# A change to a kernel

A Trainium2 kernel in raw Bass. Each change is traced through the code before it is run; then its result is given, and at the end why.

## The inputs

From the reference program:

~~~python
kernel_name = 'mk_gnn_ffn_d1_gnn_r8_a1a64c'
~~~

The reference program's inputs, by name, type and shape:

~~~text
x: float32 [12500, 256]
src: int32 [212500]
dst: int32 [212500]
edge_attr_32: float32 [212500, 32]
L0_gnn_W_down: float32 [64, 256]
L0_gnn_b_down: float32 [64]
L0_gnn_W_time: float32 [64, 32]
L0_gnn_b_time: float32 [64]
L0_gnn_W_fusion: float32 [64, 128]
L0_gnn_b_fusion: float32 [64]
L0_gnn_W_up: float32 [256, 64]
L0_gnn_b_up: float32 [256]
L0_ffn_sW1: float32 [256, 256]
L0_ffn_sb1: float32 [256]
L0_ffn_sW2: float32 [256, 128]
L0_ffn_sb2: float32 [128]
L0_ffn_sW3: float32 [128, 256]
L0_ffn_sb3: float32 [256]
L0_ffn_eW1: float32 [4, 256, 128]
L0_ffn_eb1: float32 [4, 128]
L0_ffn_eW2: float32 [4, 128, 64]
L0_ffn_eb2: float32 [4, 64]
L0_ffn_eW3: float32 [4, 64, 256]
L0_ffn_eb3: float32 [4, 256]
L0_ffn_gW: float32 [256, 4]
L0_ffn_gb: float32 [4]
~~~

## The kernel

This version passes the check below. Parts that the changes do not touch are left out, as marked.

~~~python
from contextlib import ExitStack
import concourse.bass as bass
import numpy as np
from concourse import mybir
P = 128
class Steps:
    def __init__(self):
        self.value_of = {}
        self.counts = {}
        self.queues = {}
    def engine(self, name, own_sem):
        queue = []
        self.queues[name] = queue
        def do(emit, needs=(), mark=None, sem=None):
            at = own_sem if sem is None else sem
            by = 1 if sem is None else 16
# ... lines 17 to 23 left out
    def emit(self, name, engine):
        seen = {}
        for needs, emit, sem, by in self.queues[name]:
            for need in needs:
                at, value = self.value_of[need]
                if seen.get(at, 0) < value:
                    engine.wait_ge(at, value)
                    seen[at] = value
            ins = emit(engine)
            if sem is not None:
                ins.then_inc(sem, by)
def weight_columns(d, a, ed, sh1, sh2, e, h1, h2, out):
    k = d // P
    return {
        "wd": (P, (k, a)), "wt": (ed + 1, (a,)), "wf_node": (a, (a,)), "wf_time": (a, (a,)), "wu": (a + 1, (d,)),
        "w1": (P, (k, sh1)), "w2": (P, (k, sh2)), "w3": (P, (out,)), "we1": (P, (e, k, h1)), "we2": (P, (e, h2)),
        "we3": (P, (e // 2, out)), "b3": (e + 1, (out,)), "wg": (P, (k, e)), "bg": (1, (e,)),
        "b_d": (a, (1,)), "b_f": (a, (1,)), "b_1": (P, (k,)), "b_2": (P, (1,)), "b_e1": (P, (e,)), "b_e2": (P, (e // 2,)),
    }
def gnn_ffn(nc, x, src_t, attr_t, weights, dims, out):
    f32, bf16, i32 = mybir.dt.float32, mybir.dt.bfloat16, mybir.dt.int32
    ALU, ACT, AX = mybir.AluOpType, mybir.ActivationFunctionType, mybir.AxisListType
    N, D = x.shape
    ET = src_t.shape[1]
    D, A, ED, SH1, SH2, E_, H1, H2, OUT = dims
    NT = -(-N // P)
    TG = 5
    EG = ET // TG
    assert TG * NT <= 512 and ET % TG == 0
    LG = 3
    NL = -(-EG // LG)
# ... lines 55 to 64 stand in the diff
    TN = 4
    NG = -(-NT // TN)
    K = D // P
    assert (A, D, H1, H2, E_, SH1, SH2, OUT) == (64, 256, 128, 64, 4, 256, 128, 256)
# ... lines 69 to 75 stand in the diff
            return ctx.enter_context(nc.sbuf_tensor(name, shape, dt))
        def sem(name):
            return ctx.enter_context(nc.semaphore(name))
        s_pe, s_dve, s_act, s_pool = sem("s_pe"), sem("s_dve"), sem("s_act"), sem("s_pool")
        s_w, s_src, s_zero_tail, s_zero_ends = sem("s_w"), sem("s_src"), sem("s_zero_tail"), sem("s_zero_ends")
# ... lines 81 to 86 stand in the diff
        s_xln_in = [sem(f"s_xln_in{i}") for i in range(2)]
        s_out = [sem(f"s_out{i}") for i in range(2)]
        w_all = sb("w_all", list(weights.shape), f32)
        views, at = {}, 0
        for name, (used, shape) in weight_columns(*dims).items():
            free = int(np.prod(shape))
            v = w_all[0:used, at:at + free]
            at += free
            if len(shape) > 1:
# ... lines 96 to 98 left out
        wd, wf_node, wf_time = views["wd"], views["wf_node"], views["wf_time"]
# ... lines 100 to 105 left out
        b_d, b_f, b_1, b_2 = views["b_d"], views["b_f"], views["b_1"], views["b_2"]
        b_e1, b_e2 = views["b_e1"], views["b_e2"]
        iota_row = sb("iota_row", [P, P], f32)
        iota_col = sb("iota_col", [P, 1], f32)
        iota_bf = sb("iota_bf", [P, P], bf16)
        iota_wide = sb("iota_wide", [P, P, CL * R], bf16)
        ident = sb("ident", [P, P], f32)
        before = sb("before", [P, P], bf16)
        notbefore = sb("notbefore", [P, P], bf16)
        ones_bf = sb("ones_bf", [P, P], bf16)
        ones = sb("ones", [P, P], f32)
        eps_col = sb("eps_col", [P, 1], f32)
# ... lines 118 to 126 stand in the diff
            free = int(np.prod(shape))
            words = free if dt != bf16 else (free + 1) // 2
            a = arena[0:partitions, top[0]:top[0] + words]
            top[0] += words
            assert top[0] <= ARENA, top[0]
            if dt != f32:
                a = a.bitcast(dt)[:, 0:free]
            if len(shape) == 1:
                return a
            names = "abcd"[:len(shape)]
            return a.rearrange(f"p ({' '.join(names)}) -> p {' '.join(names)}",
                               **dict(zip(names[1:], shape[1:])))
        src_i = carve([ET], i32)
        hi = carve([ET], bf16)
        lo = carve([ET], bf16)
        thr = carve([NT], f32)
        ge_count = carve([NT + 1], f32)
        tot = carve([NT + 1], f32)
        n_i = carve([NT], i32)
        c_i = carve([NT], i32)
        n_chunks = carve([NT], f32)
        end_chunk = carve([NT], f32)
        first_chunk = carve([NT], f32)
        last_chunk = carve([NT], f32)
        zeros_row = carve([NT], f32)
# ... lines 152 to 170 stand in the diff
        xn_a = carve([TN, D], f32)
# ... lines 172 to 193 stand in the diff
        x1 = [carve([TN, D], f32) for _ in range(2)]
        xn = carve([TN, D], f32)
        stat = carve([TN, 6], f32)
        mv = carve([TN, 2], f32)
        var_eps = carve([TN], f32)
        minus_half = carve([TN], f32)
        rs = carve([TN], f32)
        yt = carve([K, TN * P], f32)
        h1 = carve([K, TN * P], f32)
# ... lines 203 to 208 left out
        ge = carve([TN, E_], f32)
        sel1 = carve([TN, E_], f32)
        sel2 = carve([TN, E_], f32)
        sc = carve([TN, E_], f32)
        m1 = carve([TN], f32)
        m2 = carve([TN], f32)
        mt = carve([TN], f32)
        wa = carve([TN], f32)
        wb = carve([TN], f32)
        w5 = carve([TN, E_ + 1], f32)
# ... lines 219 to 224 stand in the diff
        pe = steps.engine("pe", s_pe)
        dve = steps.engine("dve", s_dve)
        act = steps.engine("act", s_act)
        pool = steps.engine("pool", s_pool)
        def b3d(a, n, m):
            return a.unsqueeze(2).to_broadcast([a.shape[0], n, m])
        def b3r(a, n, m):
            return a.unsqueeze(1).to_broadcast([a.shape[0], n, m])
        sp(lambda e: e.dma_start(src_i, src_t), mark="src", sem=s_src)
        sp(lambda e: e.dma_start(w_all[:], weights), mark="weights", sem=s_w)
        def load_attr(n):
            first, m = n * LG, min(LG, EG - n * LG)
            needs = [("feat", (n - NA) * LG + LG - 1)] if n >= NA else ["attr_ones"]
            sp(lambda e: e.dma_start(attr[n % NA][0:ED, 0:m * TG * P],
                                     attr_t[:, first * TG * P:(first + m) * TG * P]),
               needs, ("attr", n), s_attr[n % NA])
        dve(lambda e: e.memset(sums_all[:], 0.0), mark="zeros")
        for a in attr:
            dve(lambda e, a=a: e.memset(a[ED:ED + 1, :], 1.0), mark=("attr_ones_", id(a)))
        dve(lambda e: e.memset(ones_bf[:], 1.0), mark="attr_ones")
# ... lines 245 to 252 stand in the diff
                              allow_small_or_imprecise_dtypes=True))
        pool(lambda e: e.iota(iota_bf[:], pattern=[[1, P]], base=0, channel_multiplier=0,
                              allow_small_or_imprecise_dtypes=True))
        pool(lambda e: e.iota(iota_col[:], pattern=[[0, 1]], base=0, channel_multiplier=1,
# ... lines 257 to 332 stand in the diff
            return [("scattered", g - NP)] if g >= NP else []
        def bucket_onehot(g):
            dve(lambda e: e.tensor_tensor(onehot[g % 2], b3r(iota_bf[:, 0:NT], TG, NT), b3d(hi[:, g * TG:(g + 1) * TG], TG, NT), ALU.is_equal),
                [("counted", g - 2)] if g >= 2 else ["hi"], ("onehot", g))
        def features(g):
# ... lines 338 to 346 stand in the diff
                   (), ("places", g) if i == TG - 2 else None)
            dve(lambda e: e.tensor_tensor(picked, places3, hot_g, ALU.mult), [("places", g)] + ([("pos", g - 1)] if g else []), ("picked", g))
            def reduce_places(e):
                with nc.allow_low_precision(reason="one whole number below 2^24 and zeros: exact"):
                    return e.tensor_reduce(pos[g % NP], picked, AX.X, ALU.add)
            dve(reduce_places, [("picked", g)] + free(g), ("pos", g))
        def count_group(g):
            hot_g = onehot[g % 2]
            pe(lambda e: e.matmul(places, notbefore[:], hot_g.rearrange("p j b -> p (j b)"), start=False, stop=True, skip_group_check=True), [("picked", g)])
            for i in range(1, TG):
                pe(lambda e, i=i: e.matmul(places3[:, 0:i, :], ones_bf[:], b3r(hot_g[:, i, :], i, NT), start=False, stop=True, skip_group_check=True),
                   (), ("counted", g) if i == TG - 1 else None)
        def part_high(g):
            q = pay[g % NP]
            act(lambda e: e.activation(q[:, :, 0:A], feat_ps(g), ACT.Relu), [("feat", g)] + free(g), ("high", g))
            act(lambda e: e.activation(q[:, :, LO], lo[:, g * TG:(g + 1) * TG], ACT.Copy), ["lo"], ("lo", g))
            dve(lambda e: e.scalar_tensor_tensor(rest[g % 2], feat_ps(g), 0.0, q[:, :, 0:A], ALU.max, ALU.subtract),
                [("high", g)] + ([("low", g - 2)] if g >= 2 else []), ("rest", g))
        def part_mid(g):
            act(lambda e: e.activation(pay[g % NP][:, :, MID:MID + A], rest[g % 2], ACT.Copy), [("rest", g)], ("mid", g))
        def part_low(g):
            q = pay[g % NP]
            dve(lambda e: e.tensor_tensor(q[:, :, LOW:LOW + A], rest[g % 2], q[:, :, MID:MID + A], ALU.subtract),
# ... lines 370 to 380 stand in the diff
        BEHIND = max(lag for lag, _ in edge_stages)
        def node_first(a):
            n, w = nt[a], nt[a] * P
# ... lines 384 to 390 stand in the diff
                    sp(lambda e: e.dma_start(xg[0:rows[a][-1], full, :], xb[full * P:, :]), needs, ("x_part", a), s_x[a % 2])
                steps.value_of[("x", a)] = steps.value_of[("x_part" if full < n else "x_full", a)]
            def stats():
                for t in range(n):
                    dve(lambda e, t=t: e.bn_stats(stat_a[:, t, :], xg[:, t, :]), [("x", a)], ("stat_a", a, t))
                for t in range(n):
                    dve(lambda e, t=t: e.bn_aggr(mv_a[:, t, :], stat_a[:, t, :]), [("stat_a", a, t)] + ([("xn_a", a - 1)] if a else []), ("mv_a", a, t))
            def root():
                act(lambda e: e.activation(sd_a[:, 0:n], mv_a[:, 0:n, 1], ACT.Sqrt, bias=eps_col[:]), [("mv_a", a, n - 1)], ("sd_a", a))
            def normed():
                dve(lambda e: e.reciprocal(rs_a[:, 0:n], sd_a[:, 0:n]), [("sd_a", a)], ("rs_a", a))
                for t in range(n):
                    dve(lambda e, t=t: e.tensor_scalar(xn_a[:, t, :], xg[:, t, :], mv_a[:, t, 0:1], rs_a[:, t:t + 1], ALU.subtract, ALU.mult),
                        [("rs_a", a)] + ([("xt_ps", a - 1), ("xs_a", a - 1)] if a else []), ("xn_a", a) if t == n - 1 else None)
                dve(lambda e: e.tensor_tensor(xs_a[:, 0:n, :], xg[:, 0:n, :], xn_a[:, 0:n, :], ALU.add),
                    [("xn_a", a)] + ([("x_ln", a - 1)] if a else []), ("xs_a", a))
                sp(lambda e: e.dma_start(x_ln[a * P:(a + 1) * P, 0:n * D], xs_a[:, 0:n, :].rearrange("p t d -> p (t d)")),
                   [("xs_a", a)], ("x_ln", a), s_xln[a % 2])
            def transposes():
                for k in range(K):
                    for t in range(n):
                        pe(lambda e, k=k, t=t: e.transpose(bank[3 + k][:, t * P:(t + 1) * P], xn_a[:, t, k * P:(k + 1) * P], ident[:]),
                           [("xn_a", a)] + ([("xt_a", a - 1)] if a else []), ("xt_ps", a) if (k, t) == (K - 1, n - 1) else None)
            def evacuate():
                for k in range(K):
                    act(lambda e, k=k: e.activation(xt_a[:, k, 0:w], bank[3 + k][:, 0:w], ACT.Copy),
                        [("xt_ps", a)], ("xt_a", a) if k == K - 1 else None)
# ... lines 418 to 437 stand in the diff
                    stage(g - lag)
            if g % LG == 0 and g and g // LG + NA - 1 < NL:
# ... lines 440 to 488 stand in the diff
        dve(lambda e: e.memset(fused[A:A + 1, :], 1.0), mark="fused_one")
        def half(i, t):
            return bank[i[t // 2]][:, (t % 2) * D:(t % 2 + 1) * D]
        def prev(name, g, back=1):
# ... lines 493 to 499 stand in the diff
            dve(lambda e: e.tensor_scalar(cnt[:, 0:n], s3[:, :, A], 1.0, None, ALU.max), [summed], ("cnt", g))
            dve(lambda e: e.reciprocal(rcnt[:, 0:n], cnt[:, 0:n]), [("cnt", g)], ("rcnt", g))
            dve(lambda e: e.tensor_tensor(ntf[:, 0:n, :], s3[:, :, 0:A], b3d(rcnt[:, 0:n], n, A), ALU.mult),
                [("rcnt", g)] + prev("ntf_ps", g), ("ntf", g))
        def light_mean_t(g):
            n = nt[g]
            for t in range(n):
                pe(lambda e, t=t: e.transpose(bank[BS][0:A, t * P:(t + 1) * P], ntf[:, t, :], ident[:]),
                   [("ntf", g)] + prev("pre", g), ("ntf_ps", g) if t == n - 1 else None)
            act(lambda e: e.activation(ntf_t[:, 0:n * P], bank[BS][0:A, 0:n * P], ACT.Copy), [("ntf_ps", g)], ("ntf_t", g))
# ... lines 510 to 517 stand in the diff
            xq = x1[g % 2]
            for t in range(n):
                pe(lambda e, t=t: e.matmul(half(BX, t), fused[:, t * P:(t + 1) * P], wu, start=True, stop=True),
                   [("fused", g), "fused_one"] + prev("yt", g), ("up", g) if t == n - 1 else None)
            for t in range(0, n, 2):
                m = min(2, n - t)
                dve(lambda e, t=t, m=m: e.tensor_tensor(xq[:, t:t + m, :].rearrange("p t d -> p (t d)"), xs[g % 2][:, t:t + m, :].rearrange("p t d -> p (t d)"),
                                                        bank[BX[t // 2]][:, 0:m * D], ALU.add),
                    [("up", g), ("xs", g)] + prev("o", g, 2), ("x1", g) if t + 2 >= n else ("x1a", g))
            for t in range(n):
                dve(lambda e, t=t: e.bn_stats(stat[:, t, :], xq[:, t, :]), [("x1", g)], ("stat", g, t))
            for t in range(n):
                dve(lambda e, t=t: e.bn_aggr(mv[:, t, :], stat[:, t, :]), [("stat", g, t)] + prev("xn", g), ("mv", g, t))
            dve(lambda e: e.tensor_scalar(var_eps[:, 0:n], mv[:, 0:n, 1], EPS, None, ALU.add), [("mv", g, n - 1)], ("var_eps", g))
            pool(lambda e: e.tensor_tensor(rs[:, 0:n], var_eps[:, 0:n], minus_half[:, 0:n], ALU.pow), [("var_eps", g), "minus_half"] + prev("xn", g), ("rs", g))
            for t in range(n):
                dve(lambda e, t=t: e.tensor_scalar(xn[:, t, :], xq[:, t, :], mv[:, t, 0:1], rs[:, t:t + 1], ALU.subtract, ALU.mult),
                    [("rs", g)] + prev("y_ps", g), ("xn", g) if t == n - 1 else None)
        def light_y_t(g):
            n = nt[g]
            for k in range(K):
                for t in range(n):
                    pe(lambda e, k=k, t=t: e.transpose(bank[BX[k]][:, t * P:(t + 1) * P], xn[:, t, k * P:(k + 1) * P], ident[:]),
# ... lines 541 to 543 left out
        def light_gate(g):
            n = nt[g]
            gp = bank[BG][:, 0:n * E_]
            for t in range(n):
                at = gp[:, t * E_:(t + 1) * E_]
# ... lines 549 to 556 left out
        def light_top2(g):
            n = nt[g]
            last = [("ge", g)]
            at = [0]
# ... lines 561 to 640 left out
        def finish(g):
# ... lines 642 to 648 left out
            r0 = g * TN * P
# ... lines 650 to 674 left out
        def wait_outputs(e):
            for g in range(max(0, NG - 2), NG):
                at, value = steps.value_of[("stored", g)]
                e.wait_ge(at, value)
        with nc.Block() as block:
            @block.sync
            def _(e):
# ... lines 682 to 684 left out
            def _(e):
                steps.emit("pe", e)
            @block.vector
            def _(e):
                steps.emit("dve", e)
            @block.scalar
            def _(e):
                steps.emit("act", e)
            @block.gpsimd
            def _(e):
                steps.emit("pool", e)
def kernel(**inputs):
# ... lines 697 to 707 left out
    attr = np.zeros((ed, tiles * P), np.float32)
# ... lines 709 to 713 left out
    e, _, h1 = ew1.shape
    h2 = ew2.shape[2]
    parts = {
# ... lines 717 to 729 left out
    weights = np.zeros((P, sum(int(np.prod(shape)) for _, shape in columns.values())), np.float32)
    at = 0
# ... lines 732 to 738 left out
    for name, v in given:
        v = np.ascontiguousarray(v)
        arrays[f"in_{name}"] = v
        args.append(nc.dram_tensor(f"in_{name}", v.shape, mybir.dt.from_np(v.dtype), kind="ExternalInput").ap())
    args.append(nc.dram_tensor("out_rows", (n, d), mybir.dt.float32, kind="ExternalOutput").ap())
    gnn_ffn(nc, *args[:-1], dims, args[-1])
    return run_bass_kernel_spmd(nc, [arrays], core_ids=[0]).results[0]["out_rows"]
~~~

## The check

Each version is built for the chip and then run in the instruction-level simulator with its race detector on. The run must end, and the outputs must be finite and agree with the reference within bounds. A version can fail by a data race, a semaphore race, a deadlock, NaN or inf, wrong values, a read of memory that it has not written, or a refusal by the build. The simulator fills memory that was never written with NaN and refuses most reads of bytes that still belong to an earlier tile.

## Change 1, to the kernel above

~~~diff
--- before.py
+++ after.py
@@ -55,10 +55,18 @@
     R = 2
     CH = R * P
     SH = CH.bit_length() - 1
-    NCH = ET * P // CH + NT
     CL = 8
-    NCL = -(-NCH // CL)
-    NCH = NCL * CL
+    SHARES = (45, 35, 20)
+    cuts = [0]
+    for share in SHARES[:-1]:
+        cuts.append(cuts[-1] + max(LG, EG * share // 100 // LG * LG))
+    cuts.append(EG)
+    parts = [(cuts[k], cuts[k + 1]) for k in range(len(SHARES))]
+    part_of = [k for k, (g0, g1) in enumerate(parts) for _ in range(g0, g1)]
+    loads = [-(-((g1 - g0) * TG * P // CH + NT) // CL) for g0, g1 in parts]
+    n_ch = [n * CL for n in loads]
+    offs_at = [sum(n_ch[:k]) for k in range(len(parts))]
+    PT = max(g1 - g0 for g0, g1 in parts) * TG
     ONE, MID, LOW, LO, ROW = A, A + 1, 2 * A + 1, 3 * A + 1, 3 * A + 2
     SW = A + 1
     Z = 64
@@ -69,7 +77,8 @@
     EPS = 1e-5
     nt = [min(TN, NT - TN * g) for g in range(NG)]
     rows = [[min(P, N - (TN * g + t) * P) for t in range(nt[g])] for g in range(NG)]
-    table = nc.dram_tensor("table", (NCH * CH, ROW), bf16, kind="Internal").ap()
+    tables = [nc.dram_tensor(f"table{k}", (n * CH, ROW), bf16, kind="Internal").ap() for k, n in enumerate(n_ch)]
+    fused_dram = nc.dram_tensor("fused_node", (NG * A, TN * P), f32, kind="Internal").ap()
     x_ln = nc.dram_tensor("x_ln", (NG * P, TN * D), f32, kind="Internal").ap()
     with ExitStack() as ctx:
         def sb(name, shape, dt):
@@ -81,6 +90,8 @@
         NA, NP, NTB = 3, 6, 3
         s_attr = [sem(f"s_attr{i}") for i in range(NA)]
         s_scatter = [sem(f"s_scatter{i}") for i in range(NP)]
+        s_fused = [sem(f"s_fused{i}") for i in range(2)]
+        s_fused_in = [sem(f"s_fused_in{i}") for i in range(2)]
         s_table = [sem(f"s_table{i}") for i in range(NTB)]
         s_x = [sem(f"s_x{i}") for i in range(2)]
         s_xln = [sem(f"s_xln{i}") for i in range(2)]
@@ -118,9 +129,8 @@
         first_rank = sb("first_rank", [P, E_], f32)
         sums_all = sb("sums", [P, max(NT * SW, Z * ROW // 2)], f32)
         sums = sums_all[:, 0:NT * SW]
-        fused_node = sb("fused_node", [A, NG * TN * P], f32)
-        offs = sb("offs", [1, NCH], i32)
-        ARENA = 26500
+        offs = sb("offs", [1, sum(n_ch)], i32)
+        ARENA = 39000
         arena = sb("arena", [P, ARENA], f32)
         top = [0]
         def carve(shape, dt, partitions=P):
@@ -152,19 +162,23 @@
         base = carve([NT], f32)
         chunk_col = carve([2], f32)
         zero_idx = carve([CH // Z], i32)
-        iota_chunk = carve([NCH], f32)
-        started = carve([NCH], bf16)
+        iota_chunk = carve([max(n_ch)], f32)
+        started = carve([max(n_ch)], bf16)
         attr = [carve([LG * TG * P], f32, ED + 1) for _ in range(NA)]
         pay = [carve([TG, ROW], bf16) for _ in range(NP)]
         pos = [carve([TG], i32) for _ in range(NP)]
         onehot = [carve([TG, NT], bf16) for _ in range(2)]
         picked = carve([TG, NT], f32)
         rest = [carve([TG, A], f32) for _ in range(2)]
+        tab = [carve([CL, R, ROW], bf16) for _ in range(NTB)]
+        hot = [carve([P, CL * R], bf16) for _ in range(2)]
+        tab_lo = [carve([CL, R], bf16) for _ in range(2)]
+        sums_odd = carve([NT * SW], f32)
+        junk_v = [carve([PT], bf16) for _ in range(3)]
+        junk_a = [carve([PT], bf16) for _ in range(3)]
         shared_from = top[0]
         hi_i = carve([ET], i32)
         lo_i = carve([ET], i32)
-        junk_v = [carve([ET], bf16) for _ in range(3)]
-        junk_a = [carve([ET], bf16) for _ in range(3)]
         used_0 = top[0]
         top[0] = shared_from
         xa = [carve([TN, D], f32) for _ in range(2)]
@@ -172,22 +186,18 @@
         xs_a = carve([TN, D], f32)
         xt_a = carve([K, TN * P], f32)
         nf_a = carve([TN * P], f32, A)
+        fused_a = [carve([TN * P], f32, A) for _ in range(2)]
         stat_a = carve([TN, 6], f32)
         mv_a = carve([TN, 2], f32)
         sd_a = carve([TN], f32)
         rs_a = carve([TN], f32)
         used_1 = max(top[0], used_0)
         top[0] = 0
-        tab = [carve([CL, R, ROW], bf16) for _ in range(NTB)]
-        hot = [carve([P, CL * R], bf16) for _ in range(2)]
-        tab_lo = [carve([CL, R], bf16) for _ in range(2)]
-        sums_odd = carve([NT * SW], f32)
-        used_2 = top[0]
-        top[0] = 0
         cnt = carve([TN], f32)
         rcnt = carve([TN], f32)
         ntf = carve([TN, A], f32)
         ntf_t = carve([TN * P], f32, A)
+        fused_in = [carve([TN * P], f32, A) for _ in range(2)]
         pre = carve([TN * P], f32, A)
         fused = carve([TN * P], f32, A + 1)
         xs = [carve([TN, D], f32) for _ in range(2)]
@@ -219,6 +229,7 @@
         w_wide = carve([TN, E_ // 2, 2 * H2], f32)
         w5_t = carve([TN * P], f32, E_ + 1)
         o = [carve([TN, D], f32) for _ in range(2)]
+        assert max(used_1, top[0]) <= ARENA, (used_1, top[0])
         bank = [ctx.enter_context(nc.psum_tensor(f"bank{i}", [P, 512], f32)) for i in range(8)]
         steps = Steps()
         sp = steps.engine("sp", None)
@@ -245,8 +256,8 @@
         dve(lambda e: e.memset(ones[:], 1.0))
         dve(lambda e: e.memset(eps_col[:], EPS))
         dve(lambda e: e.memset(zeros_row, 0.0))
-        dve(lambda e: e.memset(ge_count[:, 0:1], float(ET)))
         dve(lambda e: e.memset(ge_count[:, NT:NT + 1], 0.0))
+        dve(lambda e: e.memset(sums_odd, 0.0))
         for q in pay:
             dve(lambda e, q=q: e.memset(q[:, :, ONE:ONE + 1], 1.0))
         pool(lambda e: e.iota(iota_row[:], pattern=[[1, P]], base=0, channel_multiplier=0,
@@ -257,76 +268,89 @@
                               allow_small_or_imprecise_dtypes=True))
         pool(lambda e: e.iota(first_rank[:], pattern=[[-1, E_]], base=E_, channel_multiplier=0,
                               allow_small_or_imprecise_dtypes=True))
-        pool(lambda e: e.iota(iota_chunk, pattern=[[1, NCH]], base=0, channel_multiplier=0,
+        pool(lambda e: e.iota(iota_chunk, pattern=[[1, max(n_ch)]], base=0, channel_multiplier=0,
                               allow_small_or_imprecise_dtypes=True), mark="iota")
         dve(lambda e: e.tensor_scalar(thr, iota_row[:, 0:NT], -1.0, 0.5, ALU.mult, ALU.add), ["iota"], "thr")
         dve(lambda e: e.tensor_copy(iota_wide[:], b3d(iota_bf[:], P, CL * R)))
         dve(lambda e: e.tensor_scalar(before[:], iota_row[:], iota_col[:, 0:1], None, ALU.is_gt))
         dve(lambda e: e.tensor_scalar(notbefore[:], iota_row[:], iota_col[:, 0:1], None, ALU.is_le))
         dve(lambda e: e.tensor_scalar(ident[:], iota_row[:], iota_col[:, 0:1], None, ALU.is_equal), mark="const")
-        tail = ET * P
         zsrc = sums_all[:].bitcast(bf16)
-        for n, r0 in enumerate(range(tail, NCH * CH, P * Z)):
-            m = min(P * Z, NCH * CH - r0)
-            q, left = m // Z, m % Z
-            for c0, cn, w in ((r0, q, Z), (r0 + q * Z, 1, left)):
-                if cn and w:
-                    sp(lambda e, c0=c0, cn=cn, w=w: e.dma_start(
-                        table[c0:c0 + cn * w, :].rearrange("(p r) c -> p (r c)", r=w), zsrc[0:cn, 0:w * ROW]),
-                       ["zeros"], ("tail", c0), s_zero_tail)
-                    steps.value_of["tail"] = steps.value_of[("tail", c0)]
+        for k, (g0, g1) in enumerate(parts):
+            for r0 in range((g1 - g0) * TG * P, n_ch[k] * CH, P * Z):
+                m = min(P * Z, n_ch[k] * CH - r0)
+                q, left = m // Z, m % Z
+                for c0, cn, w in ((r0, q, Z), (r0 + q * Z, 1, left)):
+                    if cn and w:
+                        sp(lambda e, k=k, c0=c0, cn=cn, w=w: e.dma_start(
+                            tables[k][c0:c0 + cn * w, :].rearrange("(p r) c -> p (r c)", r=w), zsrc[0:cn, 0:w * ROW]),
+                           ["zeros"], ("tail", k, c0), s_zero_tail)
+                        steps.value_of["tail"] = steps.value_of[("tail", k, c0)]
         for n in range(min(NA, NL)):
             load_attr(n)
         dve(lambda e: e.tensor_scalar(hi_i, src_i, 7, None, ALU.arith_shift_right), ["src"], "hi_i")
         dve(lambda e: e.tensor_copy(hi, hi_i), ["hi_i"], "hi")
-        split = 1 + (NT - 1) * 55 // 100
-        for c in range(1, split):
-            act(lambda e, c=c: e.activation(junk_a[c % 3], hi, ACT.Sign, bias=thr[:, c:c + 1], accum_out=ge_count[:, c:c + 1]),
-                ["hi", "thr"] + ([("sign", c - 3)] if c > 3 else []), ("sign", c))
-        for c in range(split, NT):
-            dve(lambda e, c=c: e.tensor_scalar(junk_v[c % 3], hi, float(c), None, ALU.is_ge, ALU.add, accum_out=ge_count[:, c:c + 1]),
-                ["hi"] + ([("ge", c - 3)] if c >= split + 3 else []), ("ge", c))
         dve(lambda e: e.tensor_scalar(lo_i, src_i, 127, None, ALU.bitwise_and), (), "lo_i")
         dve(lambda e: e.tensor_copy(lo, lo_i), ["lo_i"], "lo")
-        dve(lambda e: e.tensor_scalar(ge_count[:, 1:split], ge_count[:, 1:split], float(ET), 0.5, ALU.add, ALU.mult),
-            [("sign", split - 1)], "ge_count")
-        pe(lambda e: e.matmul(bank[1][:, 0:NT + 1], ones[:], ge_count, start=True, stop=True), ["ge_count", ("ge", NT - 1), "const"], "tot_ps")
-        dve(lambda e: e.tensor_copy(tot, bank[1][:, 0:NT + 1]), ["tot_ps"], "tot")
-        dve(lambda e: e.tensor_tensor(n_i, tot[:, 0:NT], tot[:, 1:NT + 1], ALU.subtract), ["tot"], "n_i")
-        dve(lambda e: e.tensor_scalar(c_i, n_i, SH, None, ALU.arith_shift_right), ["n_i"], "c_i")
-        dve(lambda e: e.tensor_scalar(n_chunks, c_i, 1.0, None, ALU.add), ["c_i"], "n_chunks")
-        dve(lambda e: e.tensor_tensor_scan(end_chunk, n_chunks, zeros_row, 0.0, ALU.add, ALU.add), ["n_chunks"], "end_chunk")
-        dve(lambda e: e.tensor_tensor(first_chunk, end_chunk, n_chunks, ALU.subtract), ["end_chunk"], "first_chunk")
-        dve(lambda e: e.tensor_scalar(last_chunk, end_chunk, -1.0, None, ALU.add), (), "last_chunk")
-        dve(lambda e: e.tensor_scalar(base, first_chunk, float(CH), None, ALU.mult), ["first_chunk"], "base")
-        pe(lambda e: e.matmul(bank[1][0:NT, 128:129], first_chunk[0:1, :], ones[0:1, 0:1], start=True, stop=True),
-           ["first_chunk", "tot"])
-        pe(lambda e: e.matmul(bank[1][0:NT, 129:130], last_chunk[0:1, :], ones[0:1, 0:1], start=True, stop=True),
-           ["last_chunk"], "chunk_ps")
-        dve(lambda e: e.tensor_copy(chunk_col[0:NT, :], bank[1][0:NT, 128:130]), ["chunk_ps"], "chunk_col")
-        for r in range(CH // Z):
-            dve(lambda e, r=r: e.tensor_scalar(zero_idx[0:NT, r:r + 1], chunk_col[0:NT, 1:2], float(CH // Z), float(r), ALU.mult, ALU.add),
-                ["chunk_col"], ("zero_idx", r))
-        zrows = table.rearrange("(n r) c -> n (r c)", r=Z)
-        for r in range(CH // Z):
-            pool(lambda e, r=r: e.indirect_dma_start(
-                out=zrows, out_offset=bass.IndirectOffsetOnAxis(ap=zero_idx[0:NT, r:r + 1], axis=0),
-                in_=zsrc[0:NT, 0:Z * ROW], in_offset=None, bounds_check=NCH * CH // Z - 1, oob_is_err=False),
-                 [("zero_idx", r), "tail"], ("ends", r), s_zero_ends)
-        ends = ("ends", CH // Z - 1)
-        dve(lambda e: e.tensor_scalar(started[0:NT, :], iota_chunk[0:NT, :], chunk_col[0:NT, 0:1], None, ALU.is_ge),
-            ["chunk_col"], "started")
-        for n, c0 in enumerate(range(0, NCH, 512)):
-            w = min(512, NCH - c0)
-            pe(lambda e, c0=c0, w=w, n=n: e.matmul(bank[2 + n % 2][0:1, 0:w], ones_bf[0:NT, 0:1], started[0:NT, c0:c0 + w], start=True, stop=True),
-               ["started"] + ([("offs", n - 2)] if n >= 2 else []), ("offs_ps", n))
-            dve(lambda e, c0=c0, w=w, n=n: e.tensor_scalar(offs[0:1, c0:c0 + w], bank[2 + n % 2][0:1, 0:w], -1.0, float(SW), ALU.add, ALU.mult),
-                [("offs_ps", n)], ("offs", n))
-        last_offs = ("offs", (NCH - 1) // 512)
+        def tiles_of(k):
+            return hi[:, parts[k][0] * TG:parts[k][1] * TG], (parts[k][1] - parts[k][0]) * TG
+        def sign_count(k, c):
+            h, n = tiles_of(k)
+            act(lambda e: e.activation(junk_a[c % 3][:, 0:n], h, ACT.Sign, bias=thr[:, c:c + 1], accum_out=ge_count[:, c:c + 1]),
+                ["hi", "thr"] + ([("sign", k, c - 3)] if c > 3 else []) + ([("tot_ps", k - 1)] if k else []), ("sign", k, c))
+        def compare_count(k, c, first):
+            h, n = tiles_of(k)
+            dve(lambda e: e.tensor_scalar(junk_v[c % 3][:, 0:n], h, float(c), None, ALU.is_ge, ALU.add, accum_out=ge_count[:, c:c + 1]),
+                ["hi"] + ([("ge", k, c - 3)] if c >= first + 3 else []), ("ge", k, c))
+        def sizes(k, split):
+            n = tiles_of(k)[1]
+            ps = bank[6]
+            dve(lambda e: e.memset(ge_count[:, 0:1], float(n)), [("tot_ps", k - 1)] if k else [], ("ge_all", k))
+            dve(lambda e: e.tensor_scalar(ge_count[:, 1:split], ge_count[:, 1:split], float(n), 0.5, ALU.add, ALU.mult),
+                [("sign", k, split - 1)], ("ge_count", k))
+            pe(lambda e: e.matmul(ps[:, 0:NT + 1], ones[:], ge_count, start=True, stop=True),
+               [("ge_count", k), "const"] + last_read[6] + ([("ge", k, NT - 1)] if split < NT else []), ("tot_ps", k))
+            dve(lambda e: e.tensor_copy(tot, ps[:, 0:NT + 1]), [("tot_ps", k)], ("tot", k))
+            dve(lambda e: e.tensor_tensor(n_i, tot[:, 0:NT], tot[:, 1:NT + 1], ALU.subtract), [("tot", k)], ("n_i", k))
+            dve(lambda e: e.tensor_scalar(c_i, n_i, SH, None, ALU.arith_shift_right), [("n_i", k)], ("c_i", k))
+            dve(lambda e: e.tensor_scalar(n_chunks, c_i, 1.0, None, ALU.add), [("c_i", k)], ("n_chunks", k))
+            dve(lambda e: e.tensor_tensor_scan(end_chunk, n_chunks, zeros_row, 0.0, ALU.add, ALU.add), [("n_chunks", k)], ("end_chunk", k))
+            dve(lambda e: e.tensor_tensor(first_chunk, end_chunk, n_chunks, ALU.subtract), [("end_chunk", k)], ("first_chunk", k))
+            dve(lambda e: e.tensor_scalar(last_chunk, end_chunk, -1.0, None, ALU.add), (), ("last_chunk", k))
+            dve(lambda e: e.tensor_scalar(base, first_chunk, float(CH), None, ALU.mult), [("first_chunk", k)] + ([("placed", k - 1)] if k else []), ("base", k))
+            pe(lambda e: e.matmul(ps[0:NT, 128:129], first_chunk[0:1, :], ones[0:1, 0:1], start=True, stop=True), [("first_chunk", k), ("tot", k)])
+            pe(lambda e: e.matmul(ps[0:NT, 129:130], last_chunk[0:1, :], ones[0:1, 0:1], start=True, stop=True), [("last_chunk", k)], ("chunk_ps", k))
+            dve(lambda e: e.tensor_copy(chunk_col[0:NT, :], ps[0:NT, 128:130]), [("chunk_ps", k)], ("chunk_col", k))
+            last_read[6] = [("chunk_col", k)]
+            for r in range(CH // Z):
+                dve(lambda e, r=r: e.tensor_scalar(zero_idx[0:NT, r:r + 1], chunk_col[0:NT, 1:2], float(CH // Z), float(r), ALU.mult, ALU.add),
+                    [("chunk_col", k)] + ([("ends", k - 1)] if k else []), ("zero_idx", k, r))
+            zrows = tables[k].rearrange("(n r) c -> n (r c)", r=Z)
+            for r in range(CH // Z):
+                pool(lambda e, r=r: e.indirect_dma_start(
+                    out=zrows, out_offset=bass.IndirectOffsetOnAxis(ap=zero_idx[0:NT, r:r + 1], axis=0),
+                    in_=zsrc[0:NT, 0:Z * ROW], in_offset=None, bounds_check=n_ch[k] * CH // Z - 1, oob_is_err=False),
+                     [("zero_idx", k, r), "tail"], ("ends", k) if r == CH // Z - 1 else ("end", k, r), s_zero_ends)
+            dve(lambda e: e.tensor_scalar(started[0:NT, 0:n_ch[k]], iota_chunk[0:NT, 0:n_ch[k]], chunk_col[0:NT, 0:1], None, ALU.is_ge),
+                [("chunk_col", k)], ("started", k))
+            for i, c0 in enumerate(range(0, n_ch[k], 512)):
+                w = min(512, n_ch[k] - c0)
+                b = bank[7 - i % 2][0:1, 0:w]
+                pe(lambda e, c0=c0, w=w, b=b: e.matmul(b, ones_bf[0:NT, 0:1], started[0:NT, c0:c0 + w], start=True, stop=True),
+                   [("started", k)] + last_read[7 - i % 2], ("offs_ps", k, i))
+                dve(lambda e, k=k, c0=c0, w=w, b=b: e.tensor_scalar(offs[0:1, offs_at[k] + c0:offs_at[k] + c0 + w], b, -1.0, float(SW), ALU.add, ALU.mult),
+                    [("offs_ps", k, i)], ("offs", k, i))
+                last_read[7 - i % 2] = [("offs", k, i)]
+            steps.value_of[("sized", k)] = steps.value_of[("offs", k, (n_ch[k] - 1) // 512)]
+        last_read = {6: [], 7: []}
+        split = 1 + (NT - 1) * 50 // 100
+        for c in range(1, split):
+            sign_count(0, c)
+        for c in range(split, NT):
+            compare_count(0, c, split)
+        sizes(0, split)
         places = bank[0][:, 0:TG * NT]
         places3 = places.rearrange("p (j b) -> p j b", j=TG)
-        pe(lambda e: e.matmul(places, ones[0:1, :], b3r(base[0:1, :], TG, NT), start=True, stop=True, skip_group_check=True),
-           ["base"])
         def feat_ps(g):
             return bank[1 + g % 2][:, 0:TG * A].rearrange("p (j a) -> p j a", j=TG)
         def free(g):
@@ -338,9 +362,13 @@
             for j in range(TG):
                 t = (g % LG) * TG + j
                 pe(lambda e, j=j, t=t: e.matmul(feat_ps(g)[:, j, :], attr[g // LG % NA][:, t * P:(t + 1) * P], wt, start=True, stop=True),
-                   [("attr", g // LG), "weights", last_offs] + ([("rest", g - 2)] if g >= 2 else []), ("feat", g) if j == TG - 1 else None)
+                   [("attr", g // LG), "weights", ("sized", 0)] + ([("rest", g - 2)] if g >= 2 else []), ("feat", g) if j == TG - 1 else None)
         def find_places(g):
             hot_g = onehot[g % 2]
+            k = part_of[g]
+            if g == parts[k][0]:
+                pe(lambda e: e.matmul(places, ones[0:1, :], b3r(base[0:1, :], TG, NT), start=True, stop=True, skip_group_check=True),
+                   [("base", k)] + ([("picked", g - 1)] if g else []), ("placed", k))
             pe(lambda e: e.matmul(places, before[:], hot_g.rearrange("p j b -> p (j b)"), start=False, stop=True, skip_group_check=True), [("onehot", g), "const"])
             for i in range(TG - 1):
                 pe(lambda e, i=i: e.matmul(places3[:, i + 1:TG, :], ones_bf[:], b3r(hot_g[:, i, :], TG - 1 - i, NT), start=False, stop=True, skip_group_check=True),
@@ -370,11 +398,12 @@
                 [("mid", g)], ("low", g))
         def scatter(g):
             q = g % NP
+            k = part_of[g]
             for j in range(TG):
                 pool(lambda e, j=j: e.indirect_dma_start(
-                    out=table, out_offset=bass.IndirectOffsetOnAxis(ap=pos[q][:, j:j + 1], axis=0),
-                    in_=pay[q][:, j, :], in_offset=None, bounds_check=NCH * CH - 1, oob_is_err=False),
-                     [("low", g), ("pos", g), ("lo", g), ends],
+                    out=tables[k], out_offset=bass.IndirectOffsetOnAxis(ap=pos[q][:, j:j + 1], axis=0),
+                    in_=pay[q][:, j, :], in_offset=None, bounds_check=n_ch[k] * CH - 1, oob_is_err=False),
+                     [("low", g), ("pos", g), ("lo", g), ("ends", k)],
                      ("scattered", g) if j == TG - 1 else ("scattering", g, j), s_scatter[q])
         edge_stages = [(2, count_group), (0, bucket_onehot), (1, find_places), (0, features), (3, part_low), (1, part_high),
                        (2, part_mid), (3, scatter)]
@@ -384,7 +413,7 @@
             xg, xb = xa[a % 2], x[a * TN * P:min((a + 1) * TN * P, N), :]
             def load():
                 full = sum(r == P for r in rows[a])
-                needs = [("xn_a", a - 2), ("xs_a", a - 2)] if a >= 2 else ["lo", ("sign", split - 1), ("ge", NT - 1)]
+                needs = [("xn_a", a - 2), ("xs_a", a - 2)] if a >= 2 else ["lo"]
                 if full:
                     sp(lambda e: e.dma_start(xg[:, 0:full, :], xb[0:full * P, :].rearrange("(t p) d -> p t d", p=P)), needs, ("x_full", a), s_x[a % 2])
                 if full < n:
@@ -418,20 +447,97 @@
             def down():
                 for k in range(K):
                     pe(lambda e, k=k: e.matmul(bank[5][0:A, 0:w], wd[:, k, :], xt_a[:, k, 0:w], start=k == 0, stop=k == K - 1),
-                       [("xt_a", a)], ("down", a) if k == K - 1 else None)
+                       [("xt_a", a)] + ([("fused_a", a - 1)] if a else []), ("down", a) if k == K - 1 else None)
             def down_relu():
                 act(lambda e: e.activation(nf_a[:, 0:w], bank[5][0:A, 0:w], ACT.Relu, bias=b_d), [("down", a)], ("nf_a", a))
             def fuse():
-                pe(lambda e: e.matmul(bank[6][0:A, 0:w], wf_node, nf_a[:, 0:w], start=True, stop=True), [("nf_a", a)], ("fuse", a))
+                pe(lambda e: e.matmul(bank[5][0:A, 0:w], wf_node, nf_a[:, 0:w], start=True, stop=True), [("nf_a", a)], ("fuse", a))
             def keep():
-                act(lambda e: e.activation(fused_node[:, a * TN * P:a * TN * P + w], bank[6][0:A, 0:w], ACT.Identity, bias=b_f),
-                    [("fuse", a)], ("fused_node", a))
-            return [load, lambda: None, stats, root, normed, transposes, evacuate, down, down_relu, fuse, keep]
+                act(lambda e: e.activation(fused_a[a % 2][:, 0:w], bank[5][0:A, 0:w], ACT.Identity, bias=b_f),
+                    [("fuse", a)] + ([("fused_kept", a - 2)] if a >= 2 else []), ("fused_a", a))
+            def store():
+                sp(lambda e: e.dma_start(fused_dram[a * A:(a + 1) * A, 0:w], fused_a[a % 2][:, 0:w]), [("fused_a", a)], ("fused_kept", a), s_fused[a % 2])
+            return [load, lambda: None, stats, root, normed, transposes, evacuate, down, down_relu, fuse, keep, store]
         period = max(EG // (NG + 1), 1)
         at_group = {}
         for a in range(NG):
             for k, step in enumerate(node_first(a)):
                 at_group.setdefault(a * max(period, 11) + k, []).append(step)
+        for k in range(1, len(parts)):
+            g0, g1 = parts[k - 1]
+            room = max(1, g1 - g0 - 2 * NP - 4)
+            per = -(-(NT - 1) // room)
+            for i, c in enumerate(range(1, NT, per)):
+                at_group.setdefault(g0 + NP + i, []).append(lambda k=k, c=c, per=per: [sign_count(k, x_) for x_ in range(c, min(c + per, NT))])
+            at_group.setdefault(max(g1 - NP, g0 + NP + (NT - 2) // per + 1), []).append(lambda k=k: sizes(k, NT))
+        regs = []
+        hots = [0]
+        def sum_steps(k):
+            t0 = sum(loads[:k])
+            banks = [6, 7] if k < len(parts) - 1 else [3, 4, 5, 6, 7]
+            done = [("scattered", g) for g in range(max(0, parts[k][1] - NP), parts[k][1])]
+            def load(n):
+                t = t0 + n
+                sp(lambda e: e.dma_start(tab[t % NTB], tables[k][n * CL * CH:(n + 1) * CL * CH, :].rearrange("(c p r) w -> p c r w", p=P, r=R)),
+                   ([("sum_ps", t - NTB)] if t >= NTB else []) + (done if n == 0 else []), ("tab", t), s_table[t % NTB])
+            def make_hot(n):
+                t = t0 + n
+                two = t % 2
+                dve(lambda e: e.tensor_copy(tab_lo[two], tab[t % NTB][:, :, :, LO]), [("tab", t)] + ([("hot", t - 2)] if t >= 2 else []), ("tab_lo", t))
+                dve(lambda e: e.tensor_tensor(hot[two], iota_wide[:], b3r(tab_lo[two].rearrange("p c r -> p (c r)"), P, CL * R), ALU.is_equal),
+                    [("tab_lo", t)] + ([("sum_ps", t - 2)] if t >= 2 else []), ("hot", t))
+            def ps_of(n, c):
+                h = 2 * n + c // 4
+                return bank[banks[h % len(banks)]][:, (c % 4) * SW:(c % 4 + 1) * SW], banks[h % len(banks)]
+            def add_up(n):
+                t = t0 + n
+                for c in range(CL):
+                    ps, b = ps_of(n, c)
+                    needs = [("hot", t)] + (last_read[b] if c % 4 == 0 else [])
+                    for i, (r, c0, w) in enumerate([(r, c0, w) for r in range(R) for c0, w in ((0, SW), (MID, A), (LOW, A))]):
+                        pe(lambda e, c=c, ps=ps, i=i, r=r, c0=c0, w=w: e.matmul(ps[:, 0:w], hot[t % 2][:, :, c * R + r], tab[t % NTB][:, c, r, c0:c0 + w],
+                                                                                start=i == 0, stop=i == 3 * R - 1),
+                           needs, (("sum_ps", t) if c == CL - 1 else ("sum_ps4", t)) if (c % 4, i) == (3, 3 * R - 1) else None)
+                    if c % 4 == 3:
+                        last_read[b] = [("added", t, c)]
+            def add_in(n):
+                t = t0 + n
+                at_of = [None] * CL
+                for c in range(CL):
+                    def emit(e, c=c):
+                        if not regs:
+                            regs.extend(e.alloc_register(f"column{i}") for i in range(CL))
+                        if c == 0:
+                            e.reg_load(regs, offs[0:1, t * CL:(t + 1) * CL])
+                            at_of[:] = [e.snap(r, min_val=0, max_val=(NT - 1) * SW) for r in regs]
+                        d = (sums, sums_odd)[c % 2][:, bass.ds(at_of[c], SW)]
+                        return e.tensor_tensor(d, d, ps_of(n, c)[0], ALU.add)
+                    before_it = [("added", t, c - 2)] if c >= 2 else ([("added", t - 1, CL - 2 + c)] if t else [])
+                    dve(emit, [("sum_ps4", t) if c < 4 else ("sum_ps", t), ("sized", k)] + before_it, ("added", t, c))
+            return load, make_hot, add_up, add_in
+        def sum_turns(k):
+            load, make_hot, add_up, add_in = sum_steps(k)
+            n_loads = loads[k]
+            def turn(n):
+                if n == 0:
+                    for m in range(min(NTB - 1, n_loads)):
+                        load(m)
+                if n < n_loads:
+                    if n + NTB - 1 < n_loads:
+                        load(n + NTB - 1)
+                    make_hot(n)
+                if n >= 1:
+                    add_in(n - 1)
+                if n < n_loads:
+                    add_up(n)
+            return [lambda n=n: turn(n) for n in range(n_loads + 1)]
+        for k in range(len(parts) - 1):
+            g0, g1 = parts[k + 1]
+            start = g0 + BEHIND + NP + 2
+            turns = sum_turns(k)
+            stop = g1 - NP - 1 if k + 2 < len(parts) else g1 + BEHIND
+            for i, turn in enumerate(turns):
+                at_group.setdefault(start + i * (stop - start) // len(turns), []).append(turn)
         for g in range(max(EG + BEHIND, max(at_group) + 1)):
             for lag, stage in edge_stages:
                 if 0 <= g - lag < EG:
@@ -440,49 +546,14 @@
                 load_attr(g // LG + NA - 1)
             for step in at_group.get(g, []):
                 step()
-        scatter_done = [("scattered", g) for g in range(max(0, EG - NP), EG)]
-        first_half_done = [("fused_node", NG - 1)] + [("x_ln", a) for a in range(max(0, NG - 2), NG)]
-        def load_table(n):
-            needs = [("sum_ps", n - NTB)] if n >= NTB else scatter_done + first_half_done + [("low", EG - 1), ("counted", EG - 1), ("feat", EG - 1)]
-            sp(lambda e: e.dma_start(tab[n % NTB], table[n * CL * CH:(n + 1) * CL * CH, :].rearrange("(c p r) w -> p c r w", p=P, r=R)),
-               needs, ("tab", n), s_table[n % NTB])
-        def make_hot(n):
-            two = n % 2
-            dve(lambda e: e.tensor_copy(tab_lo[two], tab[n % NTB][:, :, :, LO]), [("tab", n)] + ([("hot", n - 2)] if n >= 2 else []), ("tab_lo", n))
-            dve(lambda e: e.tensor_tensor(hot[two], iota_wide[:], b3r(tab_lo[two].rearrange("p c r -> p (c r)"), P, CL * R), ALU.is_equal),
-                [("tab_lo", n)] + ([("sum_ps", n - 2)] if n >= 2 else []), ("hot", n))
-        def add_up(n):
-            for c in range(CL):
-                ps = bank[4 * (n % 2) + c // 4][:, (c % 4) * SW:(c % 4 + 1) * SW]
-                for i, (r, c0, w) in enumerate([(r, c0, w) for r in range(R) for c0, w in ((0, SW), (MID, A), (LOW, A))]):
-                    pe(lambda e, c=c, ps=ps, i=i, r=r, c0=c0, w=w: e.matmul(ps[:, 0:w], hot[n % 2][:, :, c * R + r], tab[n % NTB][:, c, r, c0:c0 + w],
-                                                                            start=i == 0, stop=i == 3 * R - 1),
-                       [("hot", n)] + ([("added", n - 2, CL - 1)] if n >= 2 else []), ("sum_ps", n) if (c, i) == (CL - 1, 3 * R - 1) else None)
-        regs = []
-        def add_in(n):
-            at_of = [None] * CL
-            for c in range(CL):
-                def emit(e, c=c):
-                    if not regs:
-                        regs.extend(e.alloc_register(f"column{i}") for i in range(CL))
-                    if c == 0:
-                        e.reg_load(regs, offs[0:1, n * CL:(n + 1) * CL])
-                        at_of[:] = [e.snap(r, min_val=0, max_val=(NT - 1) * SW) for r in regs]
-                    d = (sums, sums_odd)[c % 2][:, bass.ds(at_of[c], SW)]
-                    return e.tensor_tensor(d, d, bank[4 * (n % 2) + c // 4][:, (c % 4) * SW:(c % 4 + 1) * SW], ALU.add)
-                before_it = ("added", n, c - 2) if c >= 2 else (("added", n - 1, CL - 2 + c) if n else "odd_zeros")
-                dve(emit, [("sum_ps", n), before_it], ("added", n, c))
-        for n in range(NCL):
-            load_table(n)
-            make_hot(n)
-            if n == 0:
-                dve(lambda e: e.memset(sums_odd, 0.0), mark="odd_zeros")
-            add_up(n)
-            if n:
-                add_in(n - 1)
-        add_in(NCL - 1)
-        dve(lambda e: e.tensor_tensor(sums, sums, sums_odd, ALU.add), [("added", NCL - 1, CL - 1), ("added", NCL - 1, CL - 2)], "summed")
+        for b in (3, 4, 5):
+            last_read[b] = [("fused_a", NG - 1), ("xt_a", NG - 1)]
+        for turn in sum_turns(len(parts) - 1):
+            turn()
+        last = sum(loads) - 1
+        dve(lambda e: e.tensor_tensor(sums, sums, sums_odd, ALU.add), [("added", last, CL - 1), ("added", last, CL - 2)], "summed")
         summed = "summed"
+        first_half_done = [(name, a) for a in range(max(0, NG - 2), NG) for name in ("x_ln", "fused_kept")]
         BX, BO, BH, BS, BG = (0, 1), (2, 3), (4, 5), 6, 7
         dve(lambda e: e.memset(minus_half, -0.5), [summed], "minus_half")
         dve(lambda e: e.memset(w5[:, :, E_:E_ + 1], 1.0))
@@ -493,7 +564,9 @@
             return [(name, g - back)] if g >= back else []
         def load_xs(g):
             sp(lambda e: e.dma_start(xs[g % 2][:, 0:nt[g], :].rearrange("p t d -> p (t d)"), x_ln[g * P:(g + 1) * P, 0:nt[g] * D]),
-               [summed] + prev("x1", g, 2), ("xs", g), s_xln_in[g % 2])
+               [summed] + first_half_done + prev("x1", g, 2), ("xs", g), s_xln_in[g % 2])
+            sp(lambda e: e.dma_start(fused_in[g % 2][:, 0:nt[g] * P], fused_dram[g * A:(g + 1) * A, 0:nt[g] * P]),
+               prev("pre", g, 2), ("fused_in", g), s_fused_in[g % 2])
         def light_mean(g):
             n = nt[g]
             s3 = sums[:, g * TN * SW:(g * TN + n) * SW].rearrange("p (t c) -> p t c", c=SW)
@@ -510,8 +583,8 @@
         def light_fuse(g):
             w = nt[g] * P
             pe(lambda e: e.matmul(bank[BS][0:A, 0:w], wf_time, ntf_t[:, 0:w], start=True, stop=True), [("ntf_t", g)], ("fuse_ps", g))
-            dve(lambda e: e.tensor_tensor(pre[:, 0:w], bank[BS][0:A, 0:w], fused_node[:, g * TN * P:g * TN * P + w], ALU.add),
-                [("fuse_ps", g)] + prev("fused", g), ("pre", g))
+            dve(lambda e: e.tensor_tensor(pre[:, 0:w], bank[BS][0:A, 0:w], fused_in[g % 2][:, 0:w], ALU.add),
+                [("fuse_ps", g), ("fused_in", g)] + prev("fused", g), ("pre", g))
             act(lambda e: e.activation(fused[0:A, 0:w], pre[:, 0:w], ACT.Relu), [("pre", g)], ("fused", g))
         def light_up(g):
             n = nt[g]
~~~

### Trace

1. The hunks in order:
 - The single `table` becomes three `tables`, cut by `SHARES`.
 - `fused_node` leaves SBUF for the DRAM tensor `fused_dram`, with semaphores `s_fused` and `s_fused_in`.
 - `offs` becomes one row over all parts. ARENA goes from 26500 to 39000 words. `tab`, `hot`, `tab_lo`, `sums_odd` and the junk buffers now live beside the edge buffers.
 - The `sums_odd` memset moves to the start.
 - Tail zeroing loops over the tables.
 - Bucket counting becomes `sign_count`, `compare_count` and `sizes(k,...)`, on banks 6 and 7, with `last_read`.
 - The `places` seed moves into `find_places` per part. `scatter` picks `tables[k]` and waits `("ends", k)`.
 - Node work moves from bank 6 to bank 5 and gains a store.
 - `sum_steps` and `sum_turns` add table k into `sums` while part k+1 is processed.
 - The light phase loads `fused_in`.

2. Space. Space. NT=79 and ET=1250 serve as an example.
 - `tab` is 3*1552 words, `hot` 2*1024, `sums_odd` 79*65=5135, `attr` 3*1920, `pay` 6*485.
 - With the index arrays the edge part is near 27,700 words. The node buffers add about 6,700, so about 34,400 against 39,000.
 - Outside the arena: weights about 14.7 KB, constants about 6.7 KB, `sums_all` 24.8 KB, `offs` about 3.5 KB. With 156,000 bytes of arena the total is near 206 KB, under the roughly 208 KiB usable. No refusal shows at this size.

3. Does `ge_count` get overwritten for part 1 while part 0 is being totalled? `sign_count` carries `("tot_ps", k - 1)`, and the column 0 memset carries the same wait. Both close it. `base` waits `("placed", k - 1)`, and `zero_idx` waits `("ends", k - 1)`.

4. Is the `places` bank reset too early at a part boundary? The seed for g=g0 is traced at step g0+1, after `count_group(g0-1)`, which stands first in `edge_stages` with lag 2. The PE queue keeps its matmuls in program order, and the reader is covered by `("picked", g - 1)`. The bank is whole for the next part.

5. Can `sizes` deadlock with the sums on bank 6? `add_up` sets `last_read[6]` to an `added` step that `add_in` queues one turn later. A `sizes` between them would put `tot` on the DVE queue ahead of that `added`.
 - Turns of part 0 end before `stop = g1 - NP - 1`, with g1 the end of part 1.
 - `sizes(2)` sits at `max(g1 - NP, ...)`, later than every turn of part 0, the last of which runs the final `add_in`.
 - Part 1's turns come after all sizing. No cycle when `start < stop`, as holds at EG=250.

6. Within the turns, `add_in(n - 1)` precedes `add_up(n)`, so with banks `[6, 7]` the `("added", t-1, 3)` and `("added", t-1, 7)` waits are on work already queued. `make_hot` waits `("sum_ps", t - 2)` before reusing `hot[two]`, and `tab` slots wait `("sum_ps", t - NTB)`. Bank sharing closes as well.

7. What does the zeroing DMA of each part read? `zsrc = sums_all[:].bitcast(bf16)`, and `sizes(k)` issues `in_=zsrc[0:NT, 0:Z * ROW]`. ROW = 3*64+2 = 194, so each partition reads 64*194 bf16 = 6208 words of `sums_all`. `sums = sums_all[:, 0:NT * SW]` is the same storage from word 0. In the old code every `ends` DMA came before any `add_in`. Now the sums of part 0 run earlier than `sizes(2)`.

8. Part 1: `ends(1)` is queued near the end of part 0. The first `add_in` is traced at `g0 + BEHIND + NP + 2`, with BEHIND 3. By then DVE has passed `("pos", g0+NP)`, whose `free` waits `("scattered", g0)`, and Pool issued that scatter after waiting `("ends", 1)`. The read of zeros is complete before the first add, so no race here and the data is zero.

9. Part 2: all turns of part 0 are traced before step g1-NP, and `sizes(2)` after them. `zero_idx` for k=2 is a later DVE instruction than those `tensor_tensor(d, d, ...)` adds, and Pool waits for it. So `ends(2)` reads `sums_all` in a settled order, but its contents are the partial feature sums of part 0. The read is ordered; its data is not zero. No printed line clears `sums_all` again or points `zsrc` elsewhere.

10. What do these bytes become? `ends(2)` fills the last chunk of each bucket in `tables[2]`, 256 rows in four writes of 64. The scatters overwrite only the rows that have an edge. A bucket with n edges leaves 256 - n%256 rows of its last chunk, at least one, as copied sums. Each fp32 sum is seen as two bf16 values. The low half is mantissa bits, close to arbitrary, and about one pattern in 256 has an all-ones exponent, hence NaN or inf. Over thousands of stale elements many such values are present.

11. Does the one-hot mask them? `hot` compares the LO column with 0..127, so a stale row is mostly an all-zero column. The matmul still multiplies 0 by the row's payload, and 0 times NaN or inf is NaN, which reaches all 128 outputs of that column. `add_in` then puts NaN into `sums`, and the light phase carries it to the output. Rows whose stale LO matches would add huge finite values besides.

12. Remaining places. `fused_in` overlays old arena bytes, but its DMA follows the `xs` load on the sp queue, and the sequencer has already waited `summed` and `first_half_done` there. `s_fused[a % 2]` increments are separated by `("fused_kept", a - 2)`, and `s_fused_in` by `("pre", g - 2)`. Reuse of bank 5 by `down` waits `("fused_a", a - 1)`. These hold.

13. Weighing. The build, slots and waits appear to hold, so no earlier failure is expected. The zero source holding live sums for the third part is certain on every schedule, since the dependencies order it that way. The first symptom should be NaN from stale bit patterns multiplied by zero; finite wrong values are the weaker alternative. The forecast is NaN or inf.

Verdict before the run: it produces NaN or inf (chance of passing: 4 in 100).

### Result

The version produced NaN or inf.

~~~text
NonfiniteError: sums has 1854 nan elements, 0.1523708710288239%
~~~

## Trying a fix

Step 9 found it. 1854 of 0.15237% gives 1216768 elements, which is 98*64*194: exactly `zsrc[0:NT, 0:Z * ROW]` with NT=98. The refused read is therefore that of an `ends` DMA from `sums`, before any matmul. The repair needs zeros outside `sums_all`, small enough for SBUF.

~~~diff
--- before.py
+++ after.py
@@ -71,4 +71,5 @@
     SW = A + 1
     Z = 64
+    ZE = 8
     TN = 4
     NG = -(-NT // TN)
@@ -130,4 +131,5 @@
         sums_all = sb("sums", [P, max(NT * SW, Z * ROW // 2)], f32)
         sums = sums_all[:, 0:NT * SW]
+        end_zeros = sb("end_zeros", [P, ZE * ROW], bf16)
         offs = sb("offs", [1, sum(n_ch)], i32)
         ARENA = 39000
@@ -162,5 +164,5 @@
         base = carve([NT], f32)
         chunk_col = carve([2], f32)
-        zero_idx = carve([CH // Z], i32)
+        zero_idx = carve([CH // ZE], i32)
         iota_chunk = carve([max(n_ch)], f32)
         started = carve([max(n_ch)], bf16)
@@ -251,4 +253,5 @@
                needs, ("attr", n), s_attr[n % NA])
         dve(lambda e: e.memset(sums_all[:], 0.0), mark="zeros")
+        dve(lambda e: e.memset(end_zeros[:], 0.0))
         for a in attr:
             dve(lambda e, a=a: e.memset(a[ED:ED + 1, :], 1.0), mark=("attr_ones_", id(a)))
@@ -323,13 +326,13 @@
             dve(lambda e: e.tensor_copy(chunk_col[0:NT, :], ps[0:NT, 128:130]), [("chunk_ps", k)], ("chunk_col", k))
             last_read[6] = [("chunk_col", k)]
-            for r in range(CH // Z):
-                dve(lambda e, r=r: e.tensor_scalar(zero_idx[0:NT, r:r + 1], chunk_col[0:NT, 1:2], float(CH // Z), float(r), ALU.mult, ALU.add),
+            for r in range(CH // ZE):
+                dve(lambda e, r=r: e.tensor_scalar(zero_idx[0:NT, r:r + 1], chunk_col[0:NT, 1:2], float(CH // ZE), float(r), ALU.mult, ALU.add),
                     [("chunk_col", k)] + ([("ends", k - 1)] if k else []), ("zero_idx", k, r))
-            zrows = tables[k].rearrange("(n r) c -> n (r c)", r=Z)
-            for r in range(CH // Z):
+            zrows = tables[k].rearrange("(n r) c -> n (r c)", r=ZE)
+            for r in range(CH // ZE):
                 pool(lambda e, r=r: e.indirect_dma_start(
                     out=zrows, out_offset=bass.IndirectOffsetOnAxis(ap=zero_idx[0:NT, r:r + 1], axis=0),
-                    in_=zsrc[0:NT, 0:Z * ROW], in_offset=None, bounds_check=n_ch[k] * CH // Z - 1, oob_is_err=False),
-                     [("zero_idx", k, r), "tail"], ("ends", k) if r == CH // Z - 1 else ("end", k, r), s_zero_ends)
+                    in_=end_zeros[0:NT, :], in_offset=None, bounds_check=n_ch[k] * CH // ZE - 1, oob_is_err=False),
+                     [("zero_idx", k, r), "tail"], ("ends", k) if r == CH // ZE - 1 else ("end", k, r), s_zero_ends)
             dve(lambda e: e.tensor_scalar(started[0:NT, 0:n_ch[k]], iota_chunk[0:NT, 0:n_ch[k]], chunk_col[0:NT, 0:1], None, ALU.is_ge),
                 [("chunk_col", k)], ("started", k))
~~~

Every `ends` DMA now reads `end_zeros`, written once, and 32 writes of 8 rows still cover the 256 rows of a last chunk. `tail` keeps `zsrc`, read before the first add. The new tensor takes 3104 bytes per partition and `zero_idx` 28 more arena words; both should fit. The remaining risk is a later race or wait fault in the turns that the NaN hid. Chance of passing: 82 in 100.

The patched version passed the check.

The pass confirms that a zero source apart from `sums_all` cures the fault. No order is added and no overlap given up; the price is 3104 bytes per partition and 32 DMAs per part instead of four. "before any matmul" is false: part 0's sum matmuls had run. Those on `tables[1]` and `tables[2]` were still to come, and only those on `tables[2]` would have met the stale rows. The `tail` writes may keep `zsrc`, since `ends(0)` waits for them. The patched version was not run on a chip.

## Why change 1 failed

The rule comes from the code: the source of the zero-fill must be zero at each of its reads. In the kernel before the change all `ends` DMAs preceded any `add_in`, because the table loads waited for the scatters and the scatters for `ends`. A chip would be harmed: unscattered rows would hold sums instead of zeros, and NaN payloads times zero stay NaN in the matmul. This was not run.

The trace in hindsight. Steps 7 and 9 decided it. Step 8 places the first `add_in` at `g0 + BEHIND + NP + 2`, but that is the place of turn 0, which has no `add_in`; `add_in(0)` stands in turn 1, which is traced after it, so the step's conclusion holds. Step 13 is false in "The first symptom should be NaN from stale bit patterns multiplied by zero"; the check stopped at the DMA's read of its bf16 source, before any such product, so step 11's path describes later damage. The example NT=79 in step 2 was a guess; the message implies 98. The pass of the patched version settles that the space, the turns and the light phase of step 12 hold in the simulator.

To carry over. When a once-only phase is split into parts that overlap later work, check each buffer it borrows as a constant source: its last read in the last part must come before the first write of the buffer's other use, or the constant must be written again before that read where the other use allows it, or it needs storage of its own. Here the sums were live, so writing the zeros again would have lost them.
